# A change to a kernel

A Trainium2 kernel in raw Bass. Each change is traced through the code before it is run; then its result is given, and at the end why.

## The inputs

From the reference program:

~~~python
kernel_name = 'mk_cond_seq_d1_seqx_r4_7206e9'
~~~

The reference program's inputs, by name, type and shape:

~~~text
x: float32 [16, 256, 256]
cond_1024: float32 [16, 256]
L0_cond_W_ada: float32 [256, 256]
L0_cond_b_ada: float32 [256]
L0_cond_ln1_g: float32 [256]
L0_cond_ln1_b: float32 [256]
L0_cond_Wqkv: float32 [3072, 256]
L0_cond_qn_g: float32 [64]
L0_cond_qn_b: float32 [64]
L0_cond_kn_g: float32 [64]
L0_cond_kn_b: float32 [64]
L0_cond_Wout: float32 [256, 1024]
L0_cond_mlp_g: float32 [256]
L0_cond_mlp_b: float32 [256]
L0_cond_Wgate: float32 [8, 256]
L0_cond_fc1s: float32 [8, 1024, 256]
L0_cond_b1s: float32 [8, 1024]
L0_cond_fc2s: float32 [8, 256, 1024]
L0_cond_b2s: float32 [8, 256]
~~~

## The kernel

This version passes the check below. Parts that the changes do not touch are left out, as marked.

~~~python
import numpy as np
import concourse.bass as bass
from concourse import mybir
from contextlib import ExitStack
F32 = mybir.dt.float32
F32R = mybir.dt.float32r
BF16 = mybir.dt.bfloat16
I32 = mybir.dt.int32
U32 = mybir.dt.uint32
ALU = mybir.AluOpType
ACT = mybir.ActivationFunctionType
AX = mybir.AxisListType
P = 128
B, N, D = 16, 256, 256
H, HD = 16, 64
E, DD = 8, 1024
# ... lines 17 to 19 left out
TT = N // P
DC = D // P
HC = DD // P
UNITS = H // 2
GU = UNITS // 2
GW = GU * 2 * HD
TILES = TOK // P
KT = CAP // P
# ... lines 28 to 33 left out
FIRST_LOOPED, LAST_LOOPED = 2, B - 3
CHUNKS = {(7, 0): ("q", 0), (7, 1): ("k", 0), (0, 0): ("q", 1), (0, 1): ("k", 1), (1, 0): ("v", 0), (1, 1): ("v", 1),
          (3, 0): ("q", 0), (3, 1): ("k", 0), (4, 0): ("q", 1), (4, 1): ("k", 1), (5, 0): ("v", 0), (5, 1): ("v", 1)}
ODD_STEPS = (0, 1, 7)
def group_of(b, hp):
    return b * 2 + (3 if hp == 7 else 1 if hp in ODD_STEPS else 2)
def batch_slots(b):
# ... lines 41 to 47 stand in the diff
def make_counts():
    table, slots = {}, []
    totals = {}
    def hit(kind, b, key):
        totals[kind] = totals.get(kind, 0) + 1
        table[kind, b, key] = totals[kind]
    for b in range(-1, B + 1):
        cur, nxt, prv = 0 <= b < B, b + 1 < B, 1 <= b <= B
        for hp, pos, name, who in batch_slots(b):
# ... lines 57 to 63 stand in the diff
            if live:
                hit("newton", b, hp)
# ... lines 66 to 77 stand in the diff
    if isinstance(b, int):
        return COUNTS[kind, b, key]
    first, second = COUNTS[kind, FIRST_LOOPED, key], COUNTS[kind, FIRST_LOOPED + 1, key]
    step = second - first
    assert COUNTS[kind, LAST_LOOPED, key] == first + step * (LAST_LOOPED - FIRST_LOOPED)
    return b * step + (first - step * FIRST_LOOPED)
def bank_free(b, key):
# ... lines 85 to 87 left out
    who, count = COUNTS["free", bi, key]
# ... lines 89 to 94 left out
def slot_bank(b, key):
    return COUNTS["bank", b if isinstance(b, int) else FIRST_LOOPED, key]
def has_second(b):
    return not isinstance(b, int) or b + 2 < B
# ... lines 99 to 106 left out
class Need:
    def __init__(self, eng):
        self.eng = eng
    def __call__(self, sem, count):
        if isinstance(count, int) and count <= 0:
            return
        self.eng.wait_ge(sem, count)
def over_batches(eng, batch):
    batch(-1, cur=False, nxt=True, prv=False)
    batch(0, cur=True, nxt=True, prv=False)
    batch(1, cur=True, nxt=True, prv=True)
    with eng.Fori(FIRST_LOOPED, LAST_LOOPED + 1) as b:
        batch(b, cur=True, nxt=True, prv=True)
    batch(B - 2, cur=True, nxt=True, prv=True)
    batch(B - 1, cur=True, nxt=False, prv=True)
    batch(B, cur=False, nxt=False, prv=True)
def build(nc, x, condT, w_adaT, vecs, w_qk, w_vT, w_outT, w_gateT, experts, b2s, consts, out):
    ctx = ExitStack()
    with ctx:
# ... lines 126 to 130 left out
        def sem(name):
            return ctx.enter_context(nc.semaphore(name))
        rows_dram = nc.dram_tensor("rows_dram", [TOK, ROW], F32, kind="Internal").ap()
        NV = vecs.shape[1]
        NCON = consts.shape[1]
        vec = sb("vec", [P, NV])
        con = sb("con", [P, NCON])
        LN1_G, LN1_B, B_ADA, MLP_G, MLP_B, GQ, BQ, GK, BK = 0, 2, 4, 6, 8, 10, 11, 12, 13
# ... lines 139 to 148 left out
        logit = sb("logit", [P, TILES, E])
        NH = 4 * GU * 2
        tok = sb("tok", [P, TT, D])
# ... lines 152 to 167 left out
        bias1 = sb("bias1", [P, DC, B])
# ... lines 169 to 171 left out
        wo_hi = sb("wo_hi", [P, UNITS, D], F32R)
        wo_lo = sb("wo_lo", [P, UNITS, D], F32R)
        wg_sb = sb("wg_sb", [P, DC, E])
        x_sb = sb("x_sb", [P, TT, D])
        xr_sb = sb("xr_sb", [P, TT, D])
        xh = sb("xh", [P, TT, D])
        hT = sb("hT", [P, DC, N])
        hT_hi = sb("hT_hi", [P, DC, N], F32R)
        hT_lo = sb("hT_lo", [P, DC, N], F32R)
# ... lines 181 to 183 left out
        qn = [sb(f"qn{i}", [P, 4, GW]) for i in range(2)]
        ssum = sb("ssum", [P, NH])
        V = [sb(f"V{i}", [P, TT, GW]) for i in range(2)]
        qkT = [sb(f"qkT{i}", [P, 2 * N]) for i in range(2)]
# ... lines 188 to 195 left out
        o_hi = sb("o_hi", [P, UNITS, N], F32R)
        o_lo = sb("o_lo", [P, UNITS, N], F32R)
        tokT = sb("tokT", [P, DC, N])
# ... lines 199 to 226 left out
        index = sb("index", [P, E * KT], I32)
# ... lines 228 to 256 left out
        pq = ps("pq", [P, 512])
        ch = [ps(f"ch{i}", [P, 512]) for i in range(2)]
# ... lines 259 to 268 left out
        x_in = sem("x_in")
        xr_in = sem("xr_in")
        tok_out = sem("tok_out")
# ... lines 272 to 276 left out
        bias1_ready = sem("bias1_ready")
# ... lines 278 to 283 left out
        qk_transposed = sem("qk_transposed")
        qk_evacuated = sem("qk_evacuated")
# ... lines 286 to 293 left out
        q_evacuated = sem("q_evacuated")
# ... lines 295 to 297 left out
        o_split = sem("o_split")
        wo_ready = sem("wo_ready")
        slot_filled = sem("slot_filled")
        act_read = sem("act_read")
        dve_read = sem("dve_read")
        chunk_summed = sem("chunk_summed")
        var_ready = sem("var_ready")
        log_var_done = sem("log_var_done")
        guess_ready = sem("guess_ready")
        rstd_ready = sem("rstd_ready")
# ... lines 308 to 313 stand in the diff
        pool_step = sem("pool_step")
        free_sem = {"act": act_read, "dve": dve_read}
        class Chain:
            def __init__(self, eng, semaphore, base=0):
                self.eng, self.sem, self.base, self.n = eng, semaphore, base, 0
# ... lines 319 to 324 left out
            def __call__(self, ins):
                self.n += 1
                ins.then_inc(self.sem, 1)
                self.eng.wait_ge(self.sem, self.count())
# ... lines 329 to 381 left out
        def three_passes(psum, l_hi, l_lo, r_hi, r_lo, first, last):
            nc.tensor.matmul(psum, l_lo, r_hi, start=first, stop=False)
            nc.tensor.matmul(psum, l_hi, r_lo, start=False, stop=False)
            return nc.tensor.matmul(psum, l_hi, r_hi, start=False, stop=last)
# ... lines 386 to 394 left out
        def w_lo_wait(eng, layer, e):
            if isinstance(e, int) and e == 0:
                eng.wait_ge((first_w1_lo_ready, first_w2_lo_ready)[layer - 1], 1)
            else:
                eng.wait_ge((w1_lo_ready, w2_lo_ready)[layer - 1], e)
# ... lines 400 to 407 left out
        def store_rows(sp, b):
# ... lines 409 to 411 left out
            sp.dma_start(r[:, 0:D].rearrange("(t p) d -> p t d", p=P), xh2[:, :, :]).then_inc(row_out, 16)
# ... lines 413 to 464 left out
        def phase23_scalar(act, power_guess):
# ... lines 466 to 473 left out
            def tokens(e):
                act.wait_ge(g_transposed, e)
                act.wait_ge(gT_lo_ready, e)
                for dst in (gT_hi, gT):
                    for c in range(DC):
                        ins = nc.scalar.activation(dst[:, c, :], mx[:, c * CAP:(c + 1) * CAP], ACT.Identity,
                                                   bias=vec[:, MLP_B + c:MLP_B + c + 1], scale=vec[:, MLP_G + c:MLP_G + c + 1])
# ... lines 481 to 484 left out
            nc.scalar.activation(gT[:, 0, :], ch[0][:, :], ACT.Identity,
                                 bias=vec[:, MLP_B:MLP_B + 1], scale=vec[:, MLP_G:MLP_G + 1]).then_inc(first_full, 1)
# ... lines 487 to 489 left out
            def expert(e, pair, par):
                for hc in range(HC):
# ... lines 492 to 495 left out
                    nc.scalar.activation(yT[:, hc % 2, :], ch[hc % 2][:, :], ACT.Gelu_apprx_tanh, bias=b1).then_inc(gelu_done, 1)
# ... lines 497 to 501 left out
        def phase23_tensor(pe):
# ... lines 503 to 540 left out
            def expert(e, pair, par):
# ... lines 542 to 554 left out
                if not is_last(e):
                    pe.wait_ge(gathered[1 - par], (next_pair(pair, par) + 1 - par) * (16 * KT))
# ... lines 557 to 562 left out
                for k in range(KT):
                    if not (isinstance(e, int) and e == 0):
                        pe.wait_ge(fc2_read, (e - 1) * KT + k + 1)
                    for hc in range(HC):
# ... lines 567 to 569 left out
                        ins = three_passes(fc2_bank[k], yT_hi[:, hc, rows], yT_lo[:, hc, rows], w2_hi[par][:, hc, :], w2_lo[par][:, hc, :],
                                           hc == 0, hc == HC - 1)
                    ins.then_inc(fc2_done, 1)
            over_experts(pe, expert)
        def phase23_vector(dve, chain, last_rows):
            V_ = nc.vector
            thr_i = kept[:, 3:4].bitcast(I32)
            dve.wait_ge(dve_read, 2 * B)
            chain(V_.tensor_reduce(top[:, :], logit[:, :, :], AX.X, ALU.max))
            top3 = top[:, :].rearrange("p (t o) -> p t o", o=1).to_broadcast([P, TILES, E])
            V_.tensor_tensor(gates[:, :, :], logit[:, :, :], top3, ALU.subtract).then_inc(logits_ready, 1)
            dve.wait_ge(exp_done, 1)
            chain(V_.tensor_reduce(top[:, :], gates[:, :, :], AX.X, ALU.add))
            chain(V_.reciprocal(top[:, :], top[:, :]))
            V_.tensor_tensor(gates[:, :, :], gates[:, :, :], top3, ALU.mult).then_inc(gates_ready, 1)
# ... lines 585 to 634 left out
            V_.tensor_tensor(rank[:, :, :], rank_a[:, :, :], above[:, :, :], ALU.add).then_inc(rank_ready, 1)
# ... lines 636 to 652 left out
            V_.tensor_tensor(flat(w1_lo), w1, flat(w1_hi).bitcast(F32), ALU.subtract).then_inc(first_w1_lo_ready, 1)
            dve.wait_ge(w2_hi_ready, 1)
            V_.tensor_tensor(flat(w2_lo[0]), w2, flat(w2_hi[0]).bitcast(F32), ALU.subtract).then_inc(first_w2_lo_ready, 1)
# ... lines 656 to 667 left out
            V_.tensor_copy(index[:, :], pq[:, 0:E * KT]).then_inc(index_ready, 1)
            dve.wait_ge(b2_in, 16)
            def low_part(lo, full, hi, ready):
                V_.tensor_tensor(lo, full, hi.bitcast(F32), ALU.subtract).then_inc(ready, 1)
            dve.wait_ge(first_transposed, 1)
            V_.tensor_scalar(gT[:, 1, :], ch[1][:, :], vec[:, MLP_G + 1:MLP_G + 2], vec[:, MLP_B + 1:MLP_B + 2],
                             ALU.mult, ALU.add).then_inc(first_other_full, 1)
# ... lines 675 to 679 left out
            V_.tensor_tensor(gT_lo[:, 0, :], gT[:, 0, :], gT_hi[:, 0, :].bitcast(F32), ALU.subtract).then_inc(gT_lo_ready, 1)
            def expert(e, pair, par):
# ... lines 682 to 699 left out
                for k in range(KT):
# ... lines 701 to 703 left out
                    b2 = b2_sb[:, e, :] if isinstance(e, int) else flat(b2_sb)[:, bass.ds(e * D, D)]
                    w = row_w[:, par, k:k + 1]
                    V_.tensor_tensor(ysum[:, k % 2, :], fc2_bank[k], b2, ALU.add).then_inc(fc2_read, 1)
# ... lines 707 to 715 stand in the diff
            def batch(b, cur, nxt, prv):
                if has_second(b):
                    need(xh_ready, b + 2)
# ... lines 719 to 725 stand in the diff
                if cur:
                    src = (x[bass.ds(b, 1)].rearrange("o (t p) d -> p (o t) d", p=P)
                           if not isinstance(b, int) else x[b].rearrange("(t p) d -> p t d", p=P))
                    sp.dma_start(xr_sb[:, :, :], src).then_inc(xr_in, 16)
# ... lines 730 to 733 left out
        def _(sp):
            sp.dma_start(x_sb[:, :, :], x[0].rearrange("(t p) d -> p t d", p=P)).then_inc(x_in, 16)
# ... lines 736 to 739 left out
            sp.dma_start(vec[:, :], vecs).then_inc(cond_in, 16)
# ... lines 741 to 750 left out
        def _(pool):
            need = Need(pool)
            def refine(b, hp, extra=0):
                count = through("newton", b, hp) + extra
                n = NH + 4
                dst, v, y, a = rstd[1 if hp == 0 else 0][:, 0:n], var[:, 0:n], guess[:, 0:n], na[:, 0:n]
                need(guess_ready, count)
                nc.gpsimd.tensor_tensor(a, y, y, ALU.mult).then_inc(pool_step, 1)
                need(pool_step, count * 3 - 2)
                nc.gpsimd.tensor_tensor(a, a, v, ALU.mult).then_inc(pool_step, 1)
                need(pool_step, count * 3 - 1)
# ... lines 762 to 767 stand in the diff
            nc.gpsimd.memset(three_halves[:, :], 1.5).then_inc(ones_ready, 1)
            need(ones_ready, 1)
            need(centring_parts, 4)
            pool.wait_ge(con_in, 16)
            nc.gpsimd.tensor_tensor(centring[:, :], centring[:, :], ident, ALU.add).then_inc(centring_ready, 1)
            refine(-1, 0)
            for c in range(DC):
# ... lines 775 to 780 stand in the diff
                    par = (hp + 1) % 2
                    if (cur and hp > 0) or (hp == 0 and prv):
                        need(inverse_ready, u)
# ... lines 784 to 797 stand in the diff
        def _(act):
            need = Need(act)
            def power_guess(b, hp, extra=0):
                count = through("newton", b, hp) + extra
                n = NH + 4
                need(var_ready, count)
                need(rstd_ready, count - 1)
                nc.scalar.activation(log_var[:, 0:n], var[:, 0:n], ACT.Ln, scale=2.0).then_inc(log_var_done, 1)
                need(log_var_done, count)
                nc.scalar.activation(guess[:, 0:n], log_var[:, 0:n], ACT.Exp, scale=-0.5).then_inc(guess_ready, 1)
# ... lines 808 to 810 left out
            nc.scalar.activation(sig[:, :, :], condT_sb[:, :, :], ACT.Exp, scale=-1.0).then_inc(cond_exp_done, 1)
            def weights_high(g, a):
                for c in range(DC):
                    act.wait_ge(w_centred, (2 * g + a) * DC + c + 1)
                    nc.scalar.activation(split_qk(w_hi, g, a, c), centred_qk(a, c), ACT.Copy).then_inc(wqk_hi_ready, 1)
            def value_weights_high():
                act.wait_ge(wv_in, DC * 16)
                for c in range(DC):
                    nc.scalar.activation(w_hi[:, c, 2 * H * HD:], raw_v(c), ACT.Copy).then_inc(wv_hi_ready, 1)
            def chunk(b, hp, pos):
                key = (hp, pos)
                bank = ch[slot_bank(b, key)]
                name, t = CHUNKS[key]
                g = group_of(b, hp)
# ... lines 825 to 838 stand in the diff
                    ahead = (cur and nxt) or (cur and hp < UNITS - 1) or (nxt and hp == UNITS - 1)
                    live = (hp, 0) in CHUNKS and (cur if hp < 2 else nxt)
# ... lines 841 to 864 stand in the diff
                        nc.scalar.activation(tokT[:, :, :].rearrange("p c n -> p (c n)"),
                                             ch[slot_bank(b, (6, 0))][:, :], ACT.Copy).then_inc(act_read, 1)
# ... lines 867 to 878 stand in the diff
                        need(inverse_ready, u - 1)
                        for g in range(2 * TT):
# ... lines 881 to 898 stand in the diff
        def _(dve):
            need = Need(dve)
# ... lines 901 to 903 left out
            for r in range(2):
                for c in range(2):
                    nc.vector.memset(centring[r * HD:(r + 1) * HD, c * HD:(c + 1) * HD], -1.0 / HD if r == c else 0.0).then_inc(centring_parts, 1)
            def silu_of_condition():
# ... lines 908 to 910 left out
                nc.vector.tensor_tensor(silu[:, :, :], sig[:, :, :], condT_sb[:, :, :], ALU.mult).then_inc(silu_ready, 1)
# ... lines 912 to 914 left out
                nc.vector.tensor_scalar(q_vec[:, :], vec[:, GQ:GQ + 2], -HD ** -0.5, None, ALU.mult).then_inc(q_vec_ready, 1)
            def shift():
# ... lines 917 to 920 left out
                ins.then_inc(bias1_ready, 1)
            def low_parts(g, a):
                for c in range(DC):
                    dve.wait_ge(wqk_hi_ready, (2 * g + a) * DC + c + 1)
                    nc.vector.tensor_tensor(split_qk(w_lo, g, a, c), centred_qk(a, c), split_qk(w_hi, g, a, c).bitcast(F32),
                                            ALU.subtract).then_inc(wqk_lo_ready, 1)
            def split_wout(pair):
                dve.wait_ge(wsmall_in, 32)
                nc.vector.tensor_copy(wo_hi[:, pair, :], wo_sb[:, pair, :]).then_inc(wo_ready, 1)
                dve.wait_ge(wo_ready, 2 * pair + 1)
                nc.vector.tensor_tensor(wo_lo[:, pair, :], wo_sb[:, pair, :], wo_hi[:, pair, :].bitcast(F32), ALU.subtract).then_inc(wo_ready, 1)
            def row_stats(rows, at):
                for t in range(TT):
                    ins = nc.vector.bn_stats(bn[:, at + t, :], rows[:, t, :])
                ins.then_inc(dve_step, 1)
                chain.n += 1
                dve.wait_ge(dve_step, chain.count())
                nc.vector.memset(held_v[:, :], 0.0)
                for t in range(TT):
                    ins = nc.vector.bn_aggr(mv[:, at + t, :], bn[:, at + t, :])
                chain(ins)
            def token_rows(b):
                need(rstd_ready, through("newton", b, 4))
                need(row_out, (b - 1) * 16)
                for t in range(TT):
                    ins = nc.vector.tensor_scalar(xh2[:, t, :], tok[:, t, :], mv[:, 2 + t, 0:1],
                                                  rstd[0][:, NH + 2 + t:NH + 3 + t], ALU.subtract, ALU.mult)
                ins.then_inc(xh2_ready, 1)
            def normalise(b, hp):
# ... lines 950 to 958 stand in the diff
                                                  factors[:, NH + t:NH + t + 1], ALU.subtract, ALU.mult)
                ins.then_inc(xh_ready, 1)
            def last_stats():
                row_stats(tok, 2)
                nc.vector.tensor_scalar(var[:, NH + 2:NH + 4], mv[:, 2:4, 1], 0.5, 0.5 * EPS, ALU.mult, ALU.add).then_inc(var_ready, 1)
            def last_rows():
# ... lines 965 to 969 left out
                ins.then_inc(xh2_ready, 1)
            def head_sums(b, hp, pos):
                name, t = CHUNKS[hp, pos]
                c = 2 * t + pos
                need(act_read, through("act", b, (hp, pos)))
                nc.vector.tensor_reduce(ssum[:, c * 8:(c + 1) * 8],
                                        sq[c % 2][:, :].rearrange("p (h d) -> p h d", d=HD), AX.X, ALU.add).then_inc(chunk_summed, 1)
            need(x_in, 16)
            row_stats(x_sb, 0)
# ... lines 979 to 997 stand in the diff
                        need(attended, u - 2)
                        nc.vector.tensor_copy(probT[:, :], mx[:, :]).then_inc(probT_ready, 1)
                    if (cur and hp > 0) or (hp == 0 and prv):
# ... lines 1001 to 1012 stand in the diff
                            nc.vector.tensor_scalar(var[:, NH:NH + 4], mv[:, :, 1], 0.5, 0.5 * EPS, ALU.mult, ALU.add)
                        if cur if hp == 1 else nxt:
# ... lines 1015 to 1051 stand in the diff
                            need(slot_filled, through("slot", b, (1, 2)))
# ... lines 1053 to 1069 stand in the diff
            def counted(b, cur, nxt, prv):
                before = chain.n
                if not isinstance(b, int):
# ... lines 1073 to 1080 left out
        def _(pe):
# ... lines 1082 to 1100 left out
            def take_bank(b, key):
                free = bank_free(b, key)
                if free:
                    need(free_sem[free[0]], free[1])
                return ch[slot_bank(b, key)]
            def chunk(b, hp, pos):
                bank = take_bank(b, (hp, pos))
                name, t = CHUNKS[hp, pos]
                if pos == 0:
                    need(hT_split, b + 1 if hp < 2 else b + 2)
                if isinstance(b, int) and b < 0 and pos == 0:
                    if hp == 3:
                        need(wqk_lo_ready, 2)
                    if hp == 5:
                        need(wv_lo_ready, DC)
                    if hp == 7:
                        need(wqk_lo_ready, 6)
                if isinstance(b, int) and b < 0 and pos == 1 and hp in (3, 7):
                    need(wqk_lo_ready, 4 if hp == 3 else 8)
                col = "qkv".index(name) * H * HD + (GW if hp in ODD_STEPS else 0)
                for c in range(DC):
                    ins = three_passes(bank[:, :], hT_hi[:, c, t * P:(t + 1) * P], hT_lo[:, c, t * P:(t + 1) * P],
                                       w_hi[:, c, col:col + GW], w_lo[:, c, col:col + GW], c == 0, c == DC - 1)
                ins.then_inc(slot_filled, 1)
            def scores(u, par):
                need(lo_ready, u + 1)
                need(prob_ready, u)
                for it in range(TT):
                    for q_part, k_part in ((qk_lo, qk_hi), (qk_hi, qk_lo), (qk_hi, qk_hi)):
                        for hh in range(2):
                            rows = slice(hh * HD, (hh + 1) * HD)
                            at = (hh * TT + it) * N
# ... lines 1133 to 1138 stand in the diff
                        ins = nc.tensor.transpose(bank[:, c * N + t * P:c * N + (t + 1) * P], rows[:, t, c * P:(c + 1) * P], ident)
                ins.then_inc(slot_filled, 1)
            def batch(b, cur, nxt, prv):
                for hp in range(UNITS):
# ... lines 1143 to 1147 left out
                        centre_weights(1, 0)
                        centre_weights(1, 1)
                    live = (hp, 0) in CHUNKS and (cur if hp < 2 else nxt)
# ... lines 1151 to 1156 stand in the diff
                        ins.then_inc(qk_transposed, 1)
                    behind = (cur and hp > 1) or (hp < 2 and prv)
                    if behind:
# ... lines 1160 to 1162 left out
                        for hh in range(2):
                            for jt in range(TT):
                                for it in range(TT):
                                    at = (hh * TT + it) * N + jt * P
                                    to = (hh * TT + jt) * N + it * P
                                    ins = nc.tensor.transpose(mx[:, to:to + P], pr[:, at:at + P], ident)
                        ins.then_inc(prob_transposed, 1)
                    if live:
# ... lines 1171 to 1180 stand in the diff
                        i = (hp - 2) % GU
                        gpar = ((hp - 2) // GU) % 2
                        if i == 0:
                            need(act_read, through("act", b, (1, 1)) if hp == 6 else through("act", b, (0, 0)) - 1)
                        for jt in range(TT):
                            for hh in range(2):
                                at = (hh * TT + jt) * N
# ... lines 1188 to 1194 stand in the diff
                    if hp == 1 and nxt:
# ... lines 1196 to 1221 stand in the diff
    import concourse.bacc as bacc
    from concourse.bass_utils import run_bass_kernel_spmd
    a = {k.removeprefix("L0_cond_"): np.asarray(v) for k, v in inputs.items()}
# ... lines 1225 to 1259 left out
~~~

## The check

Each version is built for the chip and then run in the instruction-level simulator with its race detector on. The run must end, and the outputs must be finite and agree with the reference within bounds. A version can fail by a data race, a semaphore race, a deadlock, NaN or inf, wrong values, a read of memory that it has not written, or a refusal by the build. The simulator fills memory that was never written with NaN and refuses most reads of bytes that still belong to an earlier tile. The race detector takes semaphore waits and drains, with what follows from them, as order. Queue order serves between TensorE's matmuls and transposes, except in the row-tile case below; on another engine it does not order a compute instruction's write after an earlier compute instruction's read, whatever the distance. It also counts as data races, when nothing orders them, two engines on one PSUM bank and 32-partition quadrant, reads included; two matmuls from different row tiles of one tiling mode into one bank and quadrant; and two Pool instructions in which different Q7 cores both read or both write the same 16 partitions, the cores being counted from each operand's start partition. A wait on an engine's compute instruction covers its earlier compute instructions. Most reads of SBUF or PSUM bytes last written under another tensor's name are refused, padding included.

## Change 1, to the kernel above

~~~diff
--- before.py
+++ after.py
@@ -41,7 +41,9 @@
     cur, nxt, prv = 0 <= b < B, b + 1 < B, 1 <= b <= B
     out = [(hp, pos, name, "act") for (hp, pos), (name, _) in CHUNKS.items() if (cur if hp < 2 else nxt)]
     if prv:
-        out += [(1, 3, "wout", "dve"), (6, 0, "tokT", "act"), (6, 1, "gate", "dve")]
+        out += [(2, 0, "wout_second", "dve"), (6, 0, "tokT", "act"), (6, 1, "gate", "dve")]
+    if cur:
+        out += [(6, 2, "wout_first", "dve")]
     if nxt:
         out += [(1, 2, "xT", "act")]
     return sorted(out)
@@ -57,7 +59,10 @@
             key = (hp, pos)
             hit("slot", b, key)
             hit(who, b, key)
-            slots.append((b, key, who))
+            if name == "gate":
+                slots[-1] = (b, (6, 0), who, key)
+            else:
+                slots.append((b, key, who, key))
             if name in ("q", "k"):
                 hit("chunk", b, key)
         for hp, live in ((0, cur or b < 0), (4, nxt or prv)):
@@ -66,12 +71,11 @@
         for kind, live in (("x_loaded", nxt), ("xr_loaded", cur), ("tok_stored", prv)):
             if live:
                 hit(kind, b, 0)
-    for n, (b, key, who) in enumerate(slots):
-        table["bank", b, key] = n % 2
-        table["index", b, key] = n
+    for n, (b, key, who, last) in enumerate(slots):
+        table["bank", b, key] = table["bank", b, last] = n % 2
         if n >= 2:
-            pb, pkey, pwho = slots[n - 2]
-            table["free", b, key] = (pwho, table[pwho, pb, pkey])
+            pb, _, pwho, plast = slots[n - 2]
+            table["free", b, key] = (pwho, table[pwho, pb, plast])
     return table
 COUNTS = make_counts()
 def through(kind, b, key):
@@ -308,6 +312,7 @@
         inverse_ready = sem("inverse_ready")
         hT_split = sem("hT_split")
         qn_ready = sem("qn_ready")
+        qn_others_ready = sem("qn_others_ready")
         xh_ready = sem("xh_ready")
         xh2_ready = sem("xh2_ready")
         dve_step = sem("dve_step")
@@ -707,9 +712,9 @@
                     dve.wait_ge(fc2_read, e * KT + k + 1)
                     V_.tensor_scalar(yout[par][:, k, :], ysum[:, k % 2, :], w, None, ALU.mult).then_inc(y_ready, 1)
             over_experts(dve, expert)
-        def times_rstd(par, c):
+        def times_rstd(eng, par, c):
             r = rstd[par][:, c * 8:(c + 1) * 8].rearrange("p (h o) -> p h o", o=1).to_broadcast([P, 8, HD])
-            return nc.vector.tensor_tensor(qn[par][:, c, :].rearrange("p (h d) -> p h d", d=HD),
+            return eng.tensor_tensor(qn[par][:, c, :].rearrange("p (h d) -> p h d", d=HD),
                                      raw[:, c, :].rearrange("p (h d) -> p h d", d=HD), r, ALU.mult)
         def sync_batch(sp):
             need = Need(sp)
@@ -719,7 +724,7 @@
                     sp.dma_start(x_sb[:, :, :], x[bass.ds(b + 2, 1)].rearrange("o (t p) d -> p (o t) d", p=P)
                                  if not isinstance(b, int) else x[b + 2].rearrange("(t p) d -> p t d", p=P)).then_inc(x_in, 16)
                 if prv:
-                    need(dve_read, through("dve", b, (1, 3)))
+                    need(dve_read, through("dve", b, (2, 0)))
                     dst = (out[bass.ds(b - 1, 1)].rearrange("o (t p) d -> p (o t) d", p=P)
                            if not isinstance(b, int) else out[b - 1].rearrange("(t p) d -> p t d", p=P))
                     sp.dma_start(dst, tok[:, :, :]).then_inc(tok_out, 16)
@@ -762,6 +767,7 @@
                 nc.gpsimd.tensor_tensor(a, three_halves[:, 0:n], a, ALU.subtract).then_inc(pool_step, 1)
                 need(pool_step, count * 3)
                 need(qn_ready, b * 2 + (0 if hp == 0 else 1))
+                need(qn_others_ready, (b * 2 + (0 if hp == 0 else 1)) * 2)
                 need(xh_ready, xh_before(b, hp))
                 need(xh2_ready, rows_before(b, hp) + extra)
                 nc.gpsimd.tensor_tensor(dst, a, y, ALU.mult).then_inc(rstd_ready, 1)
@@ -775,6 +781,12 @@
                 pool.wait_ge(wv_hi_ready, c + 1)
                 ins = nc.gpsimd.tensor_tensor(w_lo[:, c, 2 * H * HD:], raw_v(c), w_hi[:, c, 2 * H * HD:].bitcast(F32), ALU.subtract)
                 ins.then_inc(wv_lo_ready, 1)
+            def scale(b, hp, c):
+                g = b * 2 + (1 if hp == 0 else 2)
+                par = 1 if hp == 0 else 0
+                need(rstd_ready, through("newton", b, hp))
+                need(qk_transposed, (g - 1) * GU)
+                times_rstd(nc.gpsimd, par, c).then_inc(qn_others_ready, 1)
             def batch(b, cur, nxt, prv):
                 for hp in range(UNITS):
                     u = b * UNITS + hp
@@ -784,14 +796,21 @@
                         pr = prob[(hp - 1) % 2][:, :].rearrange("p (g n) -> p g n", n=N)
                         r = inverse[(hp - 1) % 2][:, :].rearrange("p (g o) -> p g o", o=1).to_broadcast([P, 2 * TT, N])
                         nc.gpsimd.tensor_tensor(pr, pr, r, ALU.mult).then_inc(normalised, 1)
+                    if hp == 1 and cur:
+                        refine(b, 0)
+                        scale(b, 0, 2)
+                    if hp == 5 and (nxt or prv) and not (isinstance(b, int) and b == B):
+                        refine(b, 4)
+                    if hp == 5 and nxt:
+                        scale(b, 4, 2)
+                    if hp == 2 and cur:
+                        scale(b, 0, 3)
+                    if hp == 6 and nxt:
+                        scale(b, 4, 3)
                     if (cur and nxt) or (cur and hp < UNITS - 1) or (nxt and hp == UNITS - 1):
                         need(hi_ready, u + 2)
                         need(scored, u)
                         nc.gpsimd.tensor_tensor(qk_lo[par][:, :], qkT[par][:, :], qk_hi[par][:, :].bitcast(F32), ALU.subtract).then_inc(lo_ready, 1)
-                    if hp == 1 and cur:
-                        refine(b, 0)
-                    if hp == 5 and (nxt or prv) and not (isinstance(b, int) and b == B):
-                        refine(b, 4)
             over_batches(pool, batch)
             phase23_pool(pool, refine)
         @block.scalar
@@ -825,14 +844,25 @@
                 need(slot_filled, through("slot", b, key))
                 if name != "v":
                     c = 2 * t + pos
-                    need(qn_ready, g)
+                    need(qn_ready if c < 2 else qn_others_ready, g if c < 2 else 2 * g)
                     nc.scalar.activation(raw[:, c, :], bank[:, :], ACT.Copy)
                     need(chunk_summed, through("chunk", b, key) - 2)
                     nc.scalar.activation(sq[c % 2][:, :], bank[:, :], ACT.Square).then_inc(act_read, 1)
                 else:
                     need(attended, (g - 1) * GU)
                     nc.scalar.activation(V[1 if hp in ODD_STEPS else 0][:, t, :], bank[:, :], ACT.Copy).then_inc(act_read, 1)
+            def shifted_rows(b):
+                need(slot_filled, through("slot", b, (1, 2)))
+                need(bias1_ready, 1)
+                need(hT_split, b + 1)
+                bank = ch[slot_bank(b, (1, 2))]
+                for c in range(DC):
+                    bias = (bias1[:, c, b + 1:b + 2] if isinstance(b, int) else bias1[:, c, bass.ds(b + 1, 1)])
+                    ins = nc.scalar.activation(hT[:, c, :], bank[:, c * N:(c + 1) * N], ACT.Identity,
+                                               bias=bias, scale=vec[:, LN1_G + c:LN1_G + c + 1])
+                ins.then_inc(act_read, 1)
             def batch(b, cur, nxt, prv):
+                entry = isinstance(b, int) and b < 0
                 for hp in range(UNITS):
                     u = b * UNITS + hp
                     par = (hp + 1) % 2
@@ -841,24 +871,26 @@
                     if ahead:
                         need(qk_transposed, u + 2)
                         need(lo_ready, u)
-                        if isinstance(b, int) and b < 0:
+                        if entry:
                             need(q_vec_ready, 1)
                         nc.scalar.activation(qkT[par][:, 0:N], pq[:, 0:N], ACT.Identity,
                                              bias=q_vec[:, 1:2], scale=q_vec[:, 0:1]).then_inc(q_evacuated, 1)
-                    if isinstance(b, int) and b < 0 and hp == 1:
+                    if hp == 0 and cur:
+                        chunk(b - 1, UNITS - 1, 1)
+                    if (hp - 1, 1) in CHUNKS and (cur if hp <= 2 else nxt):
+                        chunk(b, hp - 1, 1)
+                    if entry and hp == 1:
                         weights_high(0, 0)
-                    if isinstance(b, int) and b < 0 and hp == 2:
+                        shifted_rows(b)
+                    if entry and hp == 2:
                         weights_high(0, 1)
                         value_weights_high()
-                    if isinstance(b, int) and b < 0 and hp == 5:
+                    if entry and hp == 5:
                         weights_high(1, 0)
-                    if hp == 1 and cur:
-                        power_guess(b, 0)
-                    if hp == 5 and (nxt or prv) and not (isinstance(b, int) and b == B):
-                        power_guess(b, 4)
-                    if isinstance(b, int) and b < 0 and hp == 5:
-                        weights_high(1, 1)
-                    if live:
+                    if hp == 2 and nxt and not entry:
+                        shifted_rows(b)
+                    values = hp in (1, 5)
+                    if live and not values:
                         chunk(b, hp, 0)
                     if hp == 6 and prv:
                         need(slot_filled, through("slot", b, (6, 0)))
@@ -867,12 +899,22 @@
                     if (cur and hp > 1) or (hp < 2 and prv):
                         need(attended, u - 1)
                         if hp == 2 and prv:
-                            need(slot_filled, through("slot", b, (1, 3)))
+                            need(slot_filled, through("slot", b - 1, (6, 2)))
+                        if hp == 6 and prv:
+                            need(slot_filled, through("slot", b, (2, 0)))
                         nc.scalar.activation(o_hi[:, (hp - 2) % UNITS, :], av[:, 0:N], ACT.Copy).then_inc(o_hi_ready, 1)
+                    if live and values:
+                        chunk(b, hp, 0)
                     if ahead:
                         need(qk_evacuated, u + 2)
                         need(scored, u)
                         nc.scalar.activation(qk_hi[par][:, :], qkT[par][:, :], ACT.Copy).then_inc(hi_ready, 1)
+                    if hp == 1 and cur:
+                        power_guess(b, 0)
+                    if hp == 5 and (nxt or prv) and not (isinstance(b, int) and b == B):
+                        power_guess(b, 4)
+                    if entry and hp == 5:
+                        weights_high(1, 1)
                     if cur:
                         need(max_ready, u + 1)
                         need(prob_transposed, u - 1)
@@ -881,18 +923,6 @@
                             ins = nc.scalar.activation(prob[hp % 2][:, g * N:(g + 1) * N], sc[:, g * N:(g + 1) * N], ACT.Exp,
                                                        bias=m[hp % 2][:, g:g + 1], scale=-1.0, accum_out=row_sum[hp % 2][:, g:g + 1])
                         ins.then_inc(prob_ready, 1)
-                    if live:
-                        chunk(b, hp, 1)
-                    if hp == 1 and nxt:
-                        need(slot_filled, through("slot", b, (1, 2)))
-                        need(bias1_ready, 1)
-                        need(hT_split, b + 1)
-                        bank = ch[slot_bank(b, (1, 2))]
-                        for c in range(DC):
-                            bias = (bias1[:, c, b + 1:b + 2] if isinstance(b, int) else bias1[:, c, bass.ds(b + 1, 1)])
-                            ins = nc.scalar.activation(hT[:, c, :], bank[:, c * N:(c + 1) * N], ACT.Identity,
-                                                       bias=bias, scale=vec[:, LN1_G + c:LN1_G + c + 1])
-                        ins.then_inc(act_read, 1)
             over_batches(act, batch)
             phase23_scalar(act, power_guess)
         @block.vector
@@ -950,9 +980,13 @@
                 g = b * 2 + (1 if hp == 0 else 2)
                 need(rstd_ready, through("newton", b, hp))
                 need(qk_transposed, (g - 1) * GU)
-                for c in range(4):
-                    ins = times_rstd(1 if hp == 0 else 0, c)
+                for c in range(2):
+                    ins = times_rstd(nc.vector, 1 if hp == 0 else 0, c)
                 ins.then_inc(qn_ready, 1)
+            def split_rows(b):
+                need(act_read, through("act", b, (1, 2)))
+                chain(nc.vector.tensor_copy(hT_hi[:, :, :], hT[:, :, :]))
+                nc.vector.tensor_tensor(hT_lo[:, :, :], hT[:, :, :], hT_hi[:, :, :].bitcast(F32), ALU.subtract).then_inc(hT_split, 1)
             def input_rows(factors):
                 for t in range(TT):
                     ins = nc.vector.tensor_scalar(xh[:, t, :], x_sb[:, t, :], mv[:, t, 0:1],
@@ -979,19 +1013,18 @@
             nc.vector.tensor_scalar(var[:, NH:NH + 2], mv[:, 0:2, 1], 0.5, 0.5 * EPS, ALU.mult, ALU.add).then_inc(var_ready, 1)
             need(rstd_ready, 1)
             input_rows(rstd[1])
+            def flat_rows(t):
+                return t[:, :, :].rearrange("p t d -> p (t d)")
             def batch(b, cur, nxt, prv):
                 last_entry = isinstance(b, int) and b == B
+                entry = isinstance(b, int) and b < 0
                 for hp in range(UNITS):
                     u = b * UNITS + hp
-                    if isinstance(b, int) and b < 0 and hp == 2:
+                    if entry and hp == 2:
                         silu_of_condition()
                         low_parts(0, 0)
                         shift()
-                    if hp == 2 and nxt:
-                        need(act_read, through("act", b, (1, 2)))
-                        chain(nc.vector.tensor_copy(hT_hi[:, :, :], hT[:, :, :]))
-                        nc.vector.tensor_tensor(hT_lo[:, :, :], hT[:, :, :], hT_hi[:, :, :].bitcast(F32), ALU.subtract).then_inc(hT_split, 1)
-                    if isinstance(b, int) and b < 0 and hp == 2:
+                        split_rows(b)
                         low_parts(0, 1)
                     if (cur and hp > 1) or (hp < 2 and prv):
                         need(prob_transposed, u - 1)
@@ -1001,12 +1034,18 @@
                         need(prob_ready, u)
                         need(normalised, u - 2)
                         nc.vector.reciprocal(inverse[(hp - 1) % 2][:, :], row_sum[(hp - 1) % 2][:, :]).then_inc(inverse_ready, 1)
+                    if (cur and nxt) or (cur and hp < UNITS - 1) or (nxt and hp == UNITS - 1):
+                        need(q_evacuated, u + 2)
+                        nc.vector.tensor_scalar(qkT[(hp + 1) % 2][:, N:2 * N], pq[:, N:2 * N], vec[:, GK:GK + 1], vec[:, BK:BK + 1],
+                                                ALU.mult, ALU.add).then_inc(qk_evacuated, 1)
+                    if hp == 2 and cur:
+                        normalise(b, 0)
                     if hp == 6 and nxt:
                         normalise(b, 4)
                     if hp in (1, 4, 5) and (cur if hp < 2 else nxt):
                         head_sums(b, hp - 1, 1)
                     if hp == 0 and cur:
-                        head_sums(b - 1, 7, 1)
+                        head_sums(b - 1, UNITS - 1, 1)
                     if (hp == 1 and cur) or (hp == 5 and (nxt or prv) and not last_entry):
                         need(rstd_ready, through("newton", b, hp - 1) - 1)
                         if hp == 5:
@@ -1015,37 +1054,44 @@
                             need(chunk_summed, through("chunk", b, (hp - 1, 1)))
                         ins = nc.vector.tensor_scalar(var[:, 0:NH], ssum[:, :], 0.5 / HD, 0.5 * EPS, ALU.mult, ALU.add)
                         ins.then_inc(var_ready, 1)
-                    if (cur and nxt) or (cur and hp < UNITS - 1) or (nxt and hp == UNITS - 1):
-                        need(q_evacuated, u + 2)
-                        nc.vector.tensor_scalar(qkT[(hp + 1) % 2][:, N:2 * N], pq[:, N:2 * N], vec[:, GK:GK + 1], vec[:, BK:BK + 1],
-                                                ALU.mult, ALU.add).then_inc(qk_evacuated, 1)
+                    if hp == 3 and prv:
+                        need(slot_filled, through("slot", b, (2, 0)))
+                        need(dve_read, through("dve", b - 1, (6, 2)))
+                        need(tok_out, (b - 1) * 16)
+                        need(xh2_ready, b - 1)
+                        nc.vector.tensor_tensor(flat_rows(tok), flat_rows(xr_sb), ch[slot_bank(b, (2, 0))][:, :], ALU.add).then_inc(dve_read, 1)
+                    if hp == 7 and cur:
+                        need(slot_filled, through("slot", b, (6, 2)))
+                        need(xr_in, (b + 1) * 16)
+                        nc.vector.tensor_tensor(flat_rows(xr_sb), flat_rows(xr_sb), ch[slot_bank(b, (6, 2))][:, :], ALU.add).then_inc(dve_read, 1)
+                    if hp == 7 and prv and not last_entry:
+                        token_rows(b)
                     if cur:
                         need(scored, u + 1)
                         need(prob_ready, u - 1)
                         nc.vector.tensor_reduce(m[hp % 2][:, :], sc[:, :].rearrange("p (g n) -> p g n", n=N), AX.X, ALU.min).then_inc(max_ready, 1)
-                    if hp in (0, 3, 4, 7) and (cur if hp < 2 else nxt):
-                        head_sums(b, hp, 0)
                     if (cur and hp > 1) or (hp < 2 and prv):
                         need(o_hi_ready, u - 1)
                         pair = (hp - 2) % UNITS
                         nc.vector.tensor_tensor(o_lo[:, pair, :], av[:, 0:N], o_hi[:, pair, :].bitcast(F32), ALU.subtract).then_inc(o_split, 1)
-                    if hp == 2 and prv:
-                        need(slot_filled, through("slot", b, (1, 3)))
-                        need(xr_in, b * 16)
-                        need(tok_out, (b - 1) * 16)
-                        need(xh2_ready, b - 1)
-                        nc.vector.tensor_tensor(tok[:, :, :].rearrange("p t d -> p (t d)"), xr_sb[:, :, :].rearrange("p t d -> p (t d)"),
-                                                ch[slot_bank(b, (1, 3))][:, :], ALU.add).then_inc(dve_read, 1)
+                    if hp == 2 and nxt and not entry:
+                        split_rows(b)
+                    if hp in (0, 3, 4, 7) and (cur if hp < 2 else nxt):
+                        head_sums(b, hp, 0)
+                    if hp == 3 and has_second(b):
+                        need(x_in, (b + 3) * 16)
+                        row_stats(x_sb, 0)
+                    if hp == 4 and prv:
+                        need(dve_read, through("dve", b, (2, 0)))
+                        if last_entry:
+                            last_stats()
+                        else:
+                            row_stats(tok, 2)
                     if hp == 6 and prv:
                         need(slot_filled, through("slot", b, (6, 1)))
                         dst = (logit[:, (b - 1) * TT:b * TT, :].rearrange("p t e -> p (t e)") if isinstance(b, int)
                                else logit[:, :, :].rearrange("p t e -> p (t e)")[:, bass.ds((b - 1) * TT * E, TT * E)])
                         nc.vector.tensor_copy(dst, ch[slot_bank(b, (6, 1))][:, 0:TT * E]).then_inc(dve_read, 1)
-                    if isinstance(b, int) and b < 0 and hp == 5:
-                        low_parts(1, 0)
-                        low_parts(1, 1)
-                    if hp == 6 and prv and not last_entry:
-                        token_rows(b)
                     if hp == 6 and has_second(b):
                         need(rstd_ready, through("newton", b, 4))
                         if cur:
@@ -1053,17 +1099,9 @@
                         else:
                             need(slot_filled, through("slot", -1, (1, 2)))
                         input_rows(rstd[0])
-                    if hp == 2 and has_second(b):
-                        need(x_in, (b + 3) * 16)
-                        row_stats(x_sb, 0)
-                    if hp == 3 and prv:
-                        need(dve_read, through("dve", b, (1, 3)))
-                        if last_entry:
-                            last_stats()
-                        else:
-                            row_stats(tok, 2)
-                    if hp == 1 and cur:
-                        normalise(b, 0)
+                    if entry and hp == 5:
+                        low_parts(1, 0)
+                        low_parts(1, 1)
                     if isinstance(b, int) and b == 0:
                         split_wout(hp)
             per = 5
@@ -1133,6 +1171,13 @@
                             ins = nc.tensor.matmul(sc[:, at:at + N], q_part[par][rows, it * P:(it + 1) * P], k_part[par][rows, N:2 * N],
                                                    start=(q_part is qk_lo), stop=(q_part is qk_hi and k_part is qk_hi))
                 ins.then_inc(scored, 1)
+            def project(bank, pairs, last):
+                for pair in pairs:
+                    for t in range(TT):
+                        ins = three_passes(bank[:, t * D:(t + 1) * D], o_hi[:, pair, t * P:(t + 1) * P], o_lo[:, pair, t * P:(t + 1) * P],
+                                           wo_hi[:, pair, :], wo_lo[:, pair, :], pair % GU == 0 and t == 0, pair % GU == GU - 1 and t == TT - 1)
+                if last:
+                    ins.then_inc(slot_filled, 1)
             def transposed(bank, rows):
                 for c in range(DC):
                     for t in range(TT):
@@ -1151,6 +1196,7 @@
                     if ahead:
                         gpar, i = ((hp + 1) // GU) % 2, (hp + 1) % GU
                         need(qn_ready, b * 2 + (hp + 1) // GU + 1)
+                        need(qn_others_ready, 2 * (b * 2 + (hp + 1) // GU + 1))
                         need(qk_evacuated, u + 1)
                         for c, at in ((0, 0), (2, 1), (1, 2), (3, 3)):
                             ins = nc.tensor.transpose(pq[:, at * P:(at + 1) * P], qn[gpar][:, c, i * P:(i + 1) * P], ident)
@@ -1171,10 +1217,20 @@
                         chunk(b, hp, 0)
                     if hp == 6 and prv:
                         bank = take_bank(b, (6, 0))
-                        need(dve_read, through("dve", b, (1, 3)))
+                        need(dve_read, through("dve", b, (2, 0)))
                         transposed(bank, tok)
-                    if cur and hp in (2, 6):
-                        scores(u, hp % 2)
+                    if hp == 2 and prv:
+                        second = take_bank(b, (2, 0))
+                        need(o_split, u - 4)
+                        if isinstance(b, int) and b == 1:
+                            need(wo_ready, 2 * UNITS)
+                        project(second, (4, 5), False)
+                    if hp == 6 and cur:
+                        first = take_bank(b, (6, 2))
+                        need(o_split, u - 4)
+                        if isinstance(b, int) and b == 0:
+                            need(wo_ready, UNITS)
+                        project(first, (0, 1), False)
                     if behind:
                         need(probT_ready, u - 1)
                         need(o_split, u - 2)
@@ -1188,7 +1244,7 @@
                                 ins = nc.tensor.matmul(av[hh * HD:(hh + 1) * HD, 0:N], V[gpar][:, jt, i * P + hh * HD:i * P + (hh + 1) * HD],
                                                        probT[:, at:at + N], start=(jt == 0), stop=(jt == TT - 1))
                         ins.then_inc(attended, 1)
-                    if cur and hp not in (2, 6):
+                    if cur:
                         scores(u, hp % 2)
                     if live:
                         chunk(b, hp, 1)
@@ -1196,26 +1252,20 @@
                         bank = take_bank(b, (1, 2))
                         need(xh_ready, b + 2)
                         transposed(bank, xh)
-                    if hp == 1 and prv:
-                        bank = take_bank(b, (1, 3))
-                        need(o_split, u - 2)
-                        if isinstance(b, int) and b == 1:
-                            need(wo_ready, 2 * UNITS)
-                        for t in range(TT):
-                            for pair in range(UNITS):
-                                if t == 0 and pair == UNITS - 1:
-                                    need(o_split, u - 1)
-                                ins = three_passes(bank[:, t * D:(t + 1) * D], o_hi[:, pair, t * P:(t + 1) * P], o_lo[:, pair, t * P:(t + 1) * P],
-                                                   wo_hi[:, pair, :], wo_lo[:, pair, :], pair == 0, pair == UNITS - 1)
-                        ins.then_inc(slot_filled, 1)
                     if hp == 6 and prv:
-                        bank = take_bank(b, (6, 1))
+                        bank = ch[slot_bank(b, (6, 1))]
                         need(act_read, through("act", b, (6, 0)))
                         for t in range(TT):
                             for c in range(DC):
                                 ins = nc.tensor.matmul(bank[:, t * E:(t + 1) * E], tokT[:, c, t * P:(t + 1) * P], wg_sb[:, c, :],
                                                        start=(c == 0), stop=(c == DC - 1))
                         ins.then_inc(slot_filled, 1)
+                    if hp == 2 and prv:
+                        need(o_split, u - 2)
+                        project(second, (6, 7), True)
+                    if hp == 6 and cur:
+                        need(o_split, u - 2)
+                        project(first, (2, 3), True)
             over_batches(pe, batch)
             phase23_tensor(pe)
 def kernel(**inputs):
~~~

### Trace

1. Hunks in order.
 - Slot tables: (1,3) goes; (2,0) `wout_second`, (6,2) `wout_first`, both "dve", come in. The gate shares the bank of (6,0).
 - New semaphore `qn_others_ready`.
 - `times_rstd` takes an engine.
 - SP stores `tok` after (2,0).
 - Pool: `scale` writes qn chunks 2 and 3; the refines move ahead of lo_ready.
 - Scalar: pos-1 chunks move to the next step's start; `shifted_rows` moves; there are o_hi waits on (6,2) and (2,0).
 - Vector: qn chunks 0 and 1 only; the output projection is added in two halves through xr_sb and tok; several blocks move.
 - TensorE: `project` in two halves, qn_others wait, scores always after av.

2. Slots per batch. A full batch has 12 chunks plus (1,2), (2,0), (6,0) and (6,2), with the gate folded in: 16 banked slots. Batch -1 has 9, batch 0 has 14, batch 1 has 16, so batch 2 starts at n = 39 and batch 1 at 23. The parities agree, and 16 is even, so the looped `slot_bank(b - 1, ...)` names the right bank even when b-1 = 1. For bank reuse, (7,0) waits on the entry of (6,0), whose last reader is now the DVE's gate copy (6,1). (7,1) waits on (6,2). Closed.

3. Does the real increment order match the counts?
 - Scalar: the tail of (7,1) runs at hp 0 of the next batch, before (0,0). (0,1) comes at hp 1 before (1,0). (1,1) and then (1,2) come at hp 2. (3,1), (4,1), (5,1) each come at the next step's start, and (5,1) precedes (6,0). That is the sorted order. In batch -1, (1,2) at hp 1 is first. At b = 16 `cur` is false, and batch 15 has no (7,1). Closed.
 - TensorE slot_filled: (1,2) at hp 1, (2,0) at the end of hp 2, then (6,0), (6,1), (6,2). This matches.
 - DVE dve_read: (2,0) at hp 3, (6,1) at hp 6, (6,2) at hp 7. This matches inside the batches.

4. `project` accumulation. Start is set at `pair % GU == 0 and t == 0`, with GU = 4. For pairs 4..7, pair 4 at t = 0 clears the whole bank's written bits and writes columns 0..255. t = 1 has no start, finds clear bits in 256..511 and overwrites. Later pairs add. The Trainium skill's PSUM page gives exactly this: the first flag clears the 2 KiB bank, and unflagged matmuls overwrite where the bit is clear. Between the two halves the other matmuls go to av, sc or the other ch bank. The sums hold.

5. Projection operands. At hp 2, `need(o_split, u - 4)` is 8b-2, which covers pairs 4 and 5 of batch b-1; `u - 2` is 8b, which covers pairs 6 and 7. At hp 6 the waits are 8b+2 and 8b+4, for pairs 0..3. Overwrites: o_hi[0] at hp 2 waits for (6,2) of b-1, and o_hi[4] at hp 6 waits for (2,0) of b. o_lo follows o_hi_ready. wo_ready reaches 8 after hp 3 of batch 0 and 16 after hp 7; the waits are `UNITS` at b = 0 and `2 * UNITS` at b = 1. Closed.

6. xr_sb and tok. DVE at hp 7 waits `xr_in, (b + 1) * 16` and adds in place. At hp 3 of the next batch it waits dve_read of (b-1, (6,2)), so the read of xr_sb is ordered. SP's store waits on (2,0). Closed on the printed lines.

7. Pool `scale`. It writes qn[par] chunk c from raw and rstd after `rstd_ready`, with `qk_transposed` (g-1)*GU guarding the overwrite. SBUF only, so legal for Pool. Two increments per group: TensorE at b = -1, hp 7 needs 2*(-2+2+1) = 2, and the group makes 2. Scalar's raw overwrite waits 2*g for c ≥ 2. rstd overwrite also waits on the new semaphore. Covered.

8. Could the earlier refine deadlock? Pool at hp 5 waits on guess_ready before giving lo_ready. Scalar issues power_guess after qk_hi, which needs only `scored, u` and qk_evacuated. DVE's var needs head sums of (4,1), which Scalar evacuated at the start of hp 5. No edge goes back to this step's lo_ready. At hp 2 of a full batch the bank for (2,0) frees when Scalar takes (1,1) at hp 2's start, which needs qk_transposed already given. No cycle.

9. Constants that counted the old increments. Now dve_read is hit by (2,0) 16 times (b = 1..16), (6,1) 16 times and (6,2) 16 times (b = 0..15): 48 in all. Before, it was (1,3) and (6,1): 32. Does any unchanged line carry the old total? `phase23_vector` opens with `dve.wait_ge(dve_read, 2 * B)`, that is 32, and no hunk touches it. The next line is `chain(V_.tensor_reduce(top[:, :], logit[:, :, :], AX.X, ALU.max))`.

10. Following that. Through batch 15 the count is 1 + 15*3 = 46. Batch 16 adds 47 at hp 3, and the last gate copy at hp 6, `nc.vector.tensor_copy(dst, ch[...])` into logit rows 30 and 31, makes 48. So the wait for 32 can pass before that copy has completed. Is there another wait? DVE's own `need(dve_read, through("dve", b, (2, 0)))` at hp 4 is 47, which does not cover the copy. After the copy, batch 16 at hp 6 and 7 has no DVE instruction: has_second is false, cur and nxt are false, `token_rows` is excluded by last_entry. Lines 1073 to 1080 are left out; no printed line between the batches and phase 2 waits on 48.

11. Does queue order serve on DVE? The Trainium skill's VectorE page says that the drain does not make a same-engine read after write safe without a semaphore, and measures stale tails. The check accepts semaphore waits and drains as order, queue order only for TensorE. The tensor_reduce reads logit[:, 30:32, :] right behind the copy with nothing ordering them. The following subtract reads logit too, but after the chain wait on the reduce.

12. Weighing. Slot order, PSUM accumulation, o_hi and o_lo reuse, and the refine move hold as printed. The stale `2 * B` is met on every run: the final logit copy and the phase-2 reduce are an unordered write and read of SBUF on VectorE. The values may still come out right in the simulator, but the race detector should report first. The forecast is a data race on logit.

Verdict before the run: it fails with a data race (chance of passing: 7 in 100).

### Result

The version failed with a data race.

~~~text
RaceCondition: Single-core race (core 0)
READ(logit) without proper synchronization with prior op WRITE(logit) which is DVE instruction #1223, but this READ is only synchronized with DVE instructions through #1221.
Prior Instruction I-3319 : DVE TensorCopy wait:S[slot_filled]>=272 out=[dt.float32@logit_set+240:[[256, 128], [1, 16]]] in=[dt.float32@ch1_set:[[512, 128], [1, 16]]]  update:S[dve_read]++1
Current Instruction I-3321 : DVE TensorReduce wait:S[dve_read]>=32 out=[dt.float32@top_set:[[32, 128], [1, 32]]] in=[dt.float32@logit_set:[[256, 128], [8, 32], [1, 8]]] op=AluOpType.max axis=AxisListType.X  update:S[dve_step]++1
~~~

## Trying a fix

Step 9 found this fault and step 10 the gap: DVE TensorReduce I-3321 waits `S[dve_read]>=32`, while TensorCopy I-3319, DVE #1223, makes the 48th increment. The reduce is ordered only through #1221. Three `dve_read` increments now fall to each of B batches, so the opening wait must be `3 * B`.

~~~diff
--- before.py
+++ after.py
@@ -580,5 +580,5 @@
             V_ = nc.vector
             thr_i = kept[:, 3:4].bitcast(I32)
-            dve.wait_ge(dve_read, 2 * B)
+            dve.wait_ge(dve_read, 3 * B)
             chain(V_.tensor_reduce(top[:, :], logit[:, :, :], AX.X, ALU.max))
             top3 = top[:, :].rearrange("p (t o) -> p t o", o=1).to_broadcast([P, TILES, E])
~~~

The total is 16 each for (2, 0), (6, 1) and (6, 2), so 48 is reached exactly by the last gate copy, and the wait can neither pass early nor hang. The race on `logit` closes. What remains is a second fault behind the first: a left-out line with an old constant, likely in phase 2 or 3, or the in-place `xr_sb` sum against the next load. The first race came late in the run, after all batches, which speaks for the rest. Chance of passing: 80 in 100.

The patched version passed the check.

The pass confirms that a wait for 48 orders the reduce behind the last `logit` copy, and that the count reaches 48, since the run ends; the patched version was not run on a chip. The patch cures the fault and gives up no part of the change. The forecast's left-out line with an old constant was a guess, and neither it nor the `xr_sb` risk showed as a fault.

## Why change 1 failed

The rule comes from the check: queue order serves only TensorE, so a VectorE read of what VectorE wrote needs a wait that covers the write, such as one that counts the write or a later VectorE compute instruction, or a drain between them, or what follows from such waits and drains. Before the change (1,3) and (6,1) made 32 increments, so `2 * B` was the full total and covered the last copy. The hazard is real in kind; whether this pair goes stale on a chip is not run: the reduce walks 240 elements before the 16 just written.

The trace in hindsight. Steps 9 to 11 decided it, and they hold: the wait for 32, and the final copy with the reduce behind it, match the message, and the passing run bears out the 48. The 46 and 47, and the wait for 47 that stops short of the copy, follow from the code and are not in the message. Step 10 noted left-out lines between the batches and phase 2; the message settles that doubt, since it finds the reduce not ordered after the copy. The patched version keeps every other edit, so the slot counts, bank reuse, two-half projection, Pool scaling and refine order of steps 2 to 8 pass this check; on a chip they are not run.

To carry over. When a change adds or removes increments of a counting semaphore, recompute every wait on it whose count is written by hand, such as `2 * B`, also in code that the diff does not touch; waits drawn from the count table take the new totals by themselves once their keys name the new slots, as with (1,3) becoming (2,0) here.
